# A change to a kernel

A Trainium2 kernel in raw Bass. Each change is traced through the code before it is run; then its result is given, and at the end why.

## The inputs

From the reference program:

~~~python
kernel_name = 'mk_gnn_resnorm_d1_gnn_r64_a62aba'
_drawn_inputs = setup_inputs
def setup_inputs(seed: int=0):
    np.random.seed(seed)
    _w = jnp.asarray
    def _rec_inputs():
        import jax
        import jax.numpy as jnp
        _gk = jax.random.key(seed)
        x = -0.0003713 + 1 * jax.random.normal(jax.random.fold_in(_gk, 1), (100000, 128), jnp.float32)
        src = jax.random.randint(jax.random.fold_in(_gk, 2), (50000,), 0, 100000, jnp.int32)
        dst = jnp.minimum((100000 * jax.random.uniform(jax.random.fold_in(_gk, 3), (50000,)) ** 2.0).astype(jnp.int32), 99999)
        _o = jnp.argsort(dst, stable=True)
        src = src[_o]
        dst = dst[_o]
        edge_attr_64 = 0.000155561 + 1.00019 * jax.random.normal(jax.random.fold_in(_gk, 11), (50000, 64), jnp.float32)
        return (x, src, dst, edge_attr_64)
    x, src, dst, edge_attr_64 = _rec_inputs()
    def _L0_gnn_setup():
        import jax, jax.numpy as jnp
        import numpy as np
        N, E, D, ED = (100000, 9375, 128, 64)
        RMS_EPS = 1.1920929e-07
        DEG_POWER = 0.5
        key = jax.random.key(seed)
        ks = jax.random.split(key, 12)
        s = 0.05
        return {'x': jax.random.normal(ks[0], (N, D), jnp.float32), 'edge_index': jax.random.randint(ks[1], (2, E), 0, N, jnp.int32), 'edge_attr': jax.random.normal(ks[2], (E, ED), jnp.float32), 'W1n': jax.random.normal(ks[3], (D, D), jnp.float32) * s, 'b1n': jnp.zeros((D,), jnp.float32), 'W2n': jax.random.normal(ks[4], (D, D), jnp.float32) * s, 'b2n': jnp.zeros((D,), jnp.float32), 'W1e': jax.random.normal(ks[5], (ED, D), jnp.float32) * s, 'b1e': jnp.zeros((D,), jnp.float32), 'W2e': jax.random.normal(ks[6], (D, D), jnp.float32) * s, 'b2e': jnp.zeros((D,), jnp.float32), 'gin_eps': jnp.float32(0.0), 'rms_w': jnp.ones((D,), jnp.float32)}
    _L0_gnn_all = _L0_gnn_setup()
    _L0_gnn_in = {k: v for k, v in _L0_gnn_all.items() if k in ('W1n', 'b1n', 'W2n', 'b2n', 'W1e', 'b1e', 'W2e', 'b2e', 'gin_eps', 'rms_w')}
    del _L0_gnn_all
    return {'x': x, 'src': src, 'dst': dst, 'edge_attr_64': edge_attr_64, 'L0_gnn_W1n': _L0_gnn_in['W1n'], 'L0_gnn_b1n': _L0_gnn_in['b1n'], 'L0_gnn_W2n': _L0_gnn_in['W2n'], 'L0_gnn_b2n': _L0_gnn_in['b2n'], 'L0_gnn_W1e': _L0_gnn_in['W1e'], 'L0_gnn_b1e': _L0_gnn_in['b1e'], 'L0_gnn_W2e': _L0_gnn_in['W2e'], 'L0_gnn_b2e': _L0_gnn_in['b2e'], 'L0_gnn_gin_eps': _L0_gnn_in['gin_eps'], 'L0_gnn_rms_w': _L0_gnn_in['rms_w']}
def setup_inputs(seed=0):
    import zlib
    import numpy as np
    out = dict(_drawn_inputs(seed))
    spreads = {'L0_gnn_b1n': (0.0, 0.413),
     'L0_gnn_b2n': (0.0, 0.1),
     'L0_gnn_b1e': (0.0, 2.0),
     'L0_gnn_b2e': (0.0, 2.0),
     'L0_gnn_rms_w': (1.0, 0.2)}
    factors = {'edge_attr_64': 6.833, 'L0_gnn_W1e': 6.826, 'L0_gnn_W2e': 5.415}
    for name, (base, spread) in spreads.items():
        noise = np.random.default_rng([zlib.crc32(name.encode()), seed]).standard_normal(out[name].shape)
        drawn = base * np.exp(spread * noise) if base else spread * noise
        out[name] = jnp.asarray(drawn.astype(out[name].dtype))
    for name, factor in factors.items():
        out[name] = (out[name] * factor).astype(out[name].dtype)
    return out
~~~

## The kernel

This version passes the check below. Parts that the changes do not touch are left out, as marked.

~~~python
import concourse.bass as bass
from concourse import mybir
from contextlib import ExitStack
class Count:
    def __init__(self, i, per, base, first=1):
        self.i, self.per, self.base, self.first = i, per, base, first
    def __add__(self, k):
        return Count(self.i, self.per, self.base + k, self.first)
    def __sub__(self, k):
        return Count(self.i, self.per, self.base - k, self.first)
    def __mul__(self, k):
        return Count(self.i, self.per * k, self.base * k, self.first)
    def __floordiv__(self, k):
        assert self.per % k == 0
        return Count(self.i, self.per // k, self.base // k, self.first)
    def value(self):
        return self.i * self.per + self.base if self.base >= 0 else self.i * self.per - -self.base
def build(nc, x, src, dst, edge_attr, W1n, b1n, W2n, b2n, W1e, b1e, W2e, b2e, gin_eps, rms_w, out):
    f32 = mybir.dt.float32
    bf16 = mybir.dt.bfloat16
    f16 = mybir.dt.float16
    i32 = mybir.dt.int32
    ALU = mybir.AluOpType
    ACT = mybir.ActivationFunctionType
    P = 128
    N, D = x.shape
    E, ED = edge_attr.shape
    RMS_EPS = 1.1920929e-07
    EPS_FLOOR = 1e-12
    LN_EPS = 1e-05
    TB = 4
    W = TB * P
    T = -(-E // P)
    BATCHES = -(-T // TB)
    BATCHES += BATCHES % 2
    CW = BATCHES * TB
    LAST_P = E - (P - 1) * T
    FIN_B, FIN_J = (T - 1) // TB, (T - 1) % TB
    assert 0 < LAST_P < T and FIN_B == BATCHES - 1 and FIN_J < TB - 1
    NO_NODE = 2 * N
    XS = 40
    HQ = 4
    SR = 4
    EB = 4
    DR = 4
    TEMPS = 8
    DRAIN = 7
    XN_FREE = 20
    ROWS = (P - 1) // 16 * 16
    SKIP = 1000000.0
    BIG = 65536.0
    HIGH = -(-N // P)
    HIGH += HIGH % 2
    HCH = -(-HIGH // P)
    DIGIT = 2048
    assert E < 65504 and (N + P) * 2 < 2 ** 24
    NPP = N // P
    NREM = N - NPP * P
    BN = 16
    SPB = BN // TB
    BLOCKS = -(-(NPP + 1) // BN)
    LASTC = NPP - (BLOCKS - 1) * BN
    assert 0 < LASTC < BN
    STEPS = SPB * BLOCKS
    XR, AR = 4, 4
    RR, ZR = 4, 16
    OUT_LAG = 6
    agg_d = nc.dram_tensor("agg_scratch", (N + P, D), f32)
    agg_rows = agg_d[:, :]
    with ExitStack() as ctx:
        def sb(name, shape, dt=f32):
            return ctx.enter_context(nc.sbuf_tensor(name, shape, dt))
        def sem(name):
            return ctx.enter_context(nc.semaphore(name))
        def sems(name, n):
            return [sem(f"{name}{i}") for i in range(n)]
        ident = sb("ident", [P, P])
        iota_i = sb("iota_i", [P, HIGH], i32)
        iota_h = sb("iota_h", [P, HIGH], f16)
        high_i = sb("high_i", [P, HCH], i32)
        high_no = sb("high_no", [P, HCH])
        ones_b = sb("ones_b", [P, P], bf16)
        ident_h = sb("ident_h", [P, P], f16)
# ... lines 84 to 97 left out
        bias_p = sb("bias_p", [3, 3, 2, D], bf16)
        bias = sb("bias", [P, 2, TB, D], bf16)
        persistent, early = ctx, ctx.enter_context(ExitStack())
        def sb(name, shape, dt=f32):
            return early.enter_context(nc.sbuf_tensor(name, shape, dt))
        xs = sb("xs", [P, XS, TB, D])
        src_x = sb("src_x", [P, CW], i32)
# ... lines 105 to 140 left out
        def sb(name, shape, dt=f32):
            return counting.enter_context(nc.sbuf_tensor(name, shape, dt))
# ... lines 143 to 150 left out
        def sb(name, shape, dt=f32):
            return summing.enter_context(nc.sbuf_tensor(name, shape, dt))
# ... lines 153 to 155 left out
        cnt_i = sb("cnt_i", [P, HCH * P], i32)
        digit_i = sb("digit_i", [P, 2, HCH * P], i32)
        summing.close()
        def sb(name, shape, dt=f32):
            return early.enter_context(nc.sbuf_tensor(name, shape, dt))
        picked = sb("picked", [P, TB, 2, P])
        eaT = sb("eaT", [ED, 2, W])
        he = sb("he", [P, 2, W])
        msg = sb("msg", [P, 2, TB, D])
        sums = sb("sums", [P, 2, TB, D])
        scaled = sb("scaled", [P, SR, TB, D])
        early.close()
        def sb(name, shape, dt=f32):
            return persistent.enter_context(nc.sbuf_tensor(name, shape, dt))
        res = sb("res", [P, RR, TB, D])
        on = sb("on", [P, 2, BN, D])
        cT = sb("cT", [P, 2, W])
        hn = sb("hn", [P, 2, W])
        xsc = sb("xsc", [P, 2, TB, D])
        xn = sb("xn", [P, XR, BN, D])
        ag = sb("ag", [P, AR, BN, D])
        z = sb("z", [P, ZR, TB, D])
        squares = sb("squares", [P, 4, TB, D])
        ssq = sb("ssq", [P, 4, BN])
        rms = sb("rms", [P, 4, TB])
        stats = sb("stats", [P, 2, BN, 6])
        mean2 = sb("mean2", [P, 2, BN])
        apart2 = sb("apart2", [P, 2, BN])
        within = sb("within", [P, 2, BN])
        between = sb("between", [P, 2, BN])
        total = sb("total", [P, 2, BN])
        variance = sb("variance", [P, 2, BN])
        spread = sb("spread", [P, 2, BN])
        neg_mean = sb("neg_mean", [P, 4, BN])
        offset = sb("offset", [P, 4, BN])
        rstd = sb("rstd", [P, 4, BN])
        ps = [ctx.enter_context(nc.psum_tensor(f"bank{i}", [P, 512], f32)) for i in range(8)]
        src_padded = sem("src_padded")
# ... lines 194 to 202 left out
        zero_set = sem("zero_set")
        agg_zeroed = sems("agg_zeroed", 1)
        dchain = sem("dchain")
        bias_ready = sem("bias_ready")
# ... lines 207 to 225 left out
        lists_ready = sem("lists_ready")
        ea_in = sems("ea_in", 2)
        xs_in = sems("xs_in", XS)
        highq_ready = sem("highq_ready")
        picks_ready = sem("picks_ready")
# ... lines 231 to 238 left out
        eaT_ready = sem("eaT_ready")
        h_done = sem("h_done")
        h_ready = sem("h_ready")
        m_done = sem("m_done")
        msg_ready = sem("msg_ready")
        weighed = sem("weighed")
        summed = sem("summed")
        scaled_ready = sem("scaled_ready")
        scattered = sems("scattered", SR)
        fin_summed = sem("fin_summed")
        fin_scaled = sem("fin_scaled")
        fin_added = sem("fin_added")
        xn_in = sems("xn_in", XR)
        ag_in = sems("ag_in", AR)
        ag_first = sems("ag_first", SPB)
        out_sent = sems("out_sent", 2)
        cT_done = sem("cT_done")
        cT_ready = sem("cT_ready")
        hn_done = sem("hn_done")
        hn_ready = sem("hn_ready")
        o_done = sem("o_done")
        w_set = sem("w_set")
        res_ready = sem("res_ready")
        ssq_ready = sem("ssq_ready")
        rms_ready = sem("rms_ready")
        xsc_ready = sem("xsc_ready")
        q_ready = sem("q_ready")
        z_ready = sem("z_ready")
        stats_ready = sem("stats_ready")
        parts_ready = sem("parts_ready")
        between_ready = sem("between_ready")
        total_ready = sem("total_ready")
        variance_ready = sem("variance_ready")
        mean_ready = sem("mean_ready")
        spread_ready = sem("spread_ready")
        rstd_ready = sem("rstd_ready")
        fin_ready = sem("fin_ready")
        fin_last = sem("fin_last")
        offset_ready = sem("offset_ready")
        sp_passed = sem("sp_passed")
        pool_passed = sem("pool_passed")
        pe_passed = sem("pe_passed")
        block = ctx.enter_context(nc.Block())
        def at(n):
            return n.value() if isinstance(n, Count) else n
        def need(eng, s, value):
            if isinstance(value, Count):
                assert value.per * value.first + value.base > 0
            if not (isinstance(value, int) and value <= 0):
                eng.wait_ge(s, at(value))
        def apart(eng, passed):
            eng.sem_inc(passed, 1)
        def run(eng, total, unroll, step, tail=0, head=1, peel=0, begin=0):
            rounds = total // unroll - peel
            for n in range(begin, head * unroll):
                step(n, n % unroll)
            with eng.Fori(head, rounds) as i:
                for u in range(unroll):
                    step(Count(i, unroll, u, head), u)
            for n in range(rounds * unroll, total + tail):
                step(n, n % unroll)
        def live(n, total):
            return not isinstance(n, int) or 0 <= n < total
        def block_loads(B, ring):
            return (B // ring + 1 + (isinstance(B, int) and B == BLOCKS - 1)) * 16
        def ag_landed(B, slot):
            return block_loads(B, AR) - 16 * (slot == 0)
        def place(n, u):
            return n // SPB, (u // SPB) % XR, (u // SPB) % AR, (u % SPB) * TB
        ZERO_FIRST = 8
        ZERO_AHEAD = len(agg_zeroed)
        ZERO_DMAS = BLOCKS + 2
        EA_TAIL = BATCHES - LAST_P // (EB * TB) * EB
        WEIGHTS = 8
        def ea_rows(b):
            return max(0, min(EB * TB, LAST_P - b * EB * TB))
        def ea_dmas(b):
            return 1 if ea_rows(b) == EB * TB else 3 if ea_rows(b) else 2
        def ea_loaded(b):
            if isinstance(b, Count):
                return (b // (2 * EB) + 1) * 16
            return 16 * sum(ea_dmas(k) for k in range(b // EB % 2, b // EB + 1, 2))
        def plain(b):
            return min(TB, T - 1 - b * TB)
        x_main = x[0:NPP * P, :].rearrange("(p i) d -> p i d", p=P)
        ag_main = agg_d[0:NPP * P, :].rearrange("(p i) d -> p i d", p=P)
        out_main = out[0:NPP * P, :].rearrange("(p i) d -> p i d", p=P)
        @block.sync
        def _(sp):
            sp.dma_start(src_x[:, 0:LAST_P], bass.AP(src.tensor, 0, [[T, P], [1, LAST_P]])).then_inc(src_in, 16)
            sp.wait_ge(src_padded, 1)
            sp.dma_start(src_x[0:ROWS, LAST_P:T], bass.AP(src.tensor, LAST_P, [[T, ROWS], [1, T - LAST_P]])
                         ).then_inc(src_in, 16)
            sp.dma_start(src_x[ROWS:P - 1, LAST_P:T],
                         bass.AP(src.tensor, ROWS * T + LAST_P, [[T, P - 1 - ROWS], [1, T - LAST_P]])).then_inc(src_in, 16)
            sp.wait_ge(zero_set, 1)
            def zero(first, last):
                for k in range(first, min(last, BLOCKS)):
                    c, w = k * BN, min(BN, NPP - k * BN)
                    need(sp, agg_zeroed[k % ZERO_AHEAD], 16 * (k // ZERO_AHEAD))
                    sp.dma_start(ag_main[:, c:c + w, :], zeros[:, 0:w, :]).then_inc(agg_zeroed[k % ZERO_AHEAD], 16)
            zero(0, 2)
            for o, i in ((w1e[:, :], W1e), (w2e[:, :], W2e), (w1n[:, :], W1n), (w2n[:, :], W2n),
# ... lines 342 to 344 left out
                         (eps1[:, :], gin_eps.rearrange("(o d) -> o d", o=1).partition_broadcast(P))):
                sp.dma_start(o, i).then_inc(wts_in, 16)
            for lo, hi in ((1, 1 + ROWS), (1 + ROWS, P)):
                sp.dma_start(dst_x[lo:hi, 0:1], bass.AP(dst.tensor, lo * T - 1, [[T, hi - lo], [1, 1]]),
                             allow_slow_non_contiguous=True).then_inc(before_in, 16)
            for k, b2 in ((0, b2e), (1, b2n)):
                sp.dma_start(bias_r[:, k, :], b2.rearrange("(o d) -> o d", o=1).partition_broadcast(3)).then_inc(bias_in, 16)
            zero(2, ZERO_FIRST)
            def edge_loads(b):
                s, first, w, v = b % 2, b * EB * TB, min(EB * TB, T - b * EB * TB), ea_rows(b)
                def rows(lo, hi, n):
                    sp.dma_start(ea[lo:hi, s, 0:n, :].rearrange("p t d -> p (t d)"),
                                 bass.AP(edge_attr.tensor, (lo * T + first) * ED, [[T * ED, hi - lo], [1, n * ED]])
                                 ).then_inc(ea_in[s], 16)
                need(sp, eaT_done, (b - 1) * EB)
                if v == EB * TB:
                    rows(0, P, EB * TB)
                else:
                    rows(0, ROWS, w)
                    rows(ROWS, P - 1, w)
                    if v:
                        rows(P - 1, P, v)
            for b in range(2):
                edge_loads(b)
            zero(ZERO_FIRST, BLOCKS)
            sp.dma_start(agg_d[NPP * P:N, :], zeros[0:NREM, 0, :]).then_inc(agg_zeroed[BLOCKS % ZERO_AHEAD], 16)
            sp.dma_start(agg_d[N:N + P, :], zeros[:, 0, :]).then_inc(agg_zeroed[(BLOCKS + 1) % ZERO_AHEAD], 16)
            for b in range(2, -(-BATCHES // EB)):
                edge_loads(b)
            def load_block(tile, slot, whole, view, B, landed):
                if isinstance(B, int) and B == BLOCKS - 1:
                    sp.dma_start(tile[:, slot, 0:LASTC, :], view[:, B * BN:NPP, :]).then_inc(landed, 16)
                    sp.dma_start(tile[0:NREM, slot, LASTC, :], whole[NPP * P:N, :]).then_inc(landed, 16)
                else:
                    sp.dma_start(tile[:, slot, :, :], view[:, bass.ds(at(B * BN), BN), :]).then_inc(landed, 16)
            sp.wait_ge(msg_ready, BATCHES - XN_FREE)
            for B in range(XR):
                load_block(xn, B, x, x_main, B, xn_in[B])
            sp.wait_ge(fin_added, 16)
            for h in range(SPB):
                sp.dma_start(ag[:, 0, h * TB:(h + 1) * TB, :], ag_main[:, h * TB:(h + 1) * TB, :]).then_inc(ag_first[h], 16)
            def node_block(B, u):
                if live(B, BLOCKS):
                    if not isinstance(B, int) or B > 0:
                        need(sp, cT_done, (B - AR + 1) * SPB)
                        load_block(ag, u % AR, agg_d, ag_main, B, ag_in[u % AR])
                    if not isinstance(B, int) or B >= XR:
                        sp.wait_ge(xsc_ready, at((B - XR + 1) * SPB))
                        load_block(xn, u % XR, x, x_main, B, xn_in[u % XR])
                C, o = B - OUT_LAG, (u - OUT_LAG) % 2
                if live(C, BLOCKS):
                    need(sp, fin_ready, (C + 1) * SPB)
                    need(sp, fin_last, (C + 1) * SPB)
                    if isinstance(C, int) and C == BLOCKS - 1:
                        sp.dma_start(out_main[:, C * BN:NPP, :], on[:, o, 0:LASTC, :]).then_inc(out_sent[o], 16)
                        sp.dma_start(out[NPP * P:N, :], on[0:NREM, o, LASTC, :]).then_inc(out_sent[o], 16)
                    else:
                        sp.dma_start(out_main[:, bass.ds(at(C * BN), BN), :], on[:, o, :, :]).then_inc(out_sent[o], 16)
            run(sp, BLOCKS, XR, node_block, tail=OUT_LAG, head=2)
            for o in range(2):
                blocks = len(range(o, BLOCKS, 2))
                sp.wait_ge(out_sent[o], 16 * (blocks + int((BLOCKS - 1) % 2 == o)))
        @block.gpsimd
        def _(pool):
            pool.memset(src_x[:, LAST_P:CW], 0).then_inc(src_padded, 1)
            pool.memset(ident[:, :], 0.0).then_inc(consts, 1)
            pool.memset(low_m[:, :], 1.0).then_inc(consts, 1)
            pool.memset(up_m[:, :], 1.0).then_inc(consts, 1)
            pool.iota(iota_i[:, :], pattern=[[1, HIGH]], base=0, channel_multiplier=0).then_inc(consts, 1)
            pool.wait_ge(consts, 3)
            pool.affine_select(out=ident[:, :], in_=ident[:, :], compare_op=ALU.not_equal, fill=1.0, base=0,
                               pattern=[[-1, P]], channel_multiplier=1).then_inc(ident_s, 1)
            pool.iota(high_i[:, :], pattern=[[P, HCH]], base=0, channel_multiplier=1).then_inc(consts, 1)
            pool.iota(gidx_i[:, :], pattern=[[1, T]], base=1, channel_multiplier=T).then_inc(consts, 1)
            pool.iota(fin_no_i[:, :], pattern=[[1, 1]], base=N, channel_multiplier=1).then_inc(consts, 1)
            pool.affine_select(out=low_m[:, :], in_=low_m[:, :], compare_op=ALU.is_gt, fill=0.0, base=0,
                               pattern=[[-1, P]], channel_multiplier=1).then_inc(consts, 1)
# ... lines 422 to 424 left out
            def gather(t):
                b, j = t // TB, t % TB
                if b == XS - TEMPS and j == 0:
                    pool.wait_ge(lists_ready, 1)
                if b >= XS and j == 0:
                    pool.wait_ge(msg_ready, b - XS + 1)
                pool.indirect_dma_start(out=xs[:, b % XS, j, :], out_offset=None, in_=x,
                                        in_offset=bass.IndirectOffsetOnAxis(ap=src_x[:, t:t + 1], axis=0)
                                        ).then_inc(xs_in[b % XS], 16)
            def scatter(t):
                b, j = t // TB, t % TB
                pool.wait_ge(scaled_ready, t + 1)
                pool.indirect_dma_start(out=agg_rows,
                                        out_offset=bass.IndirectOffsetOnAxis(ap=sca_i[:, t:t + 1], axis=0),
                                        in_=scaled[:, b % SR, j, :], in_offset=None,
                                        bounds_check=N - 1, oob_is_err=False).then_inc(scattered[b % SR], 16)
# ... lines 441 to 444 left out
            for k in range(ZERO_AHEAD):
                pool.wait_ge(agg_zeroed[k], 16 * len(range(k, ZERO_DMAS, ZERO_AHEAD)))
            beside = T - 1 - DRAIN * TB
            for t in range(T - 1):
# ... lines 449 to 455 left out
            pool.indirect_dma_start(out=agg_rows, out_offset=bass.IndirectOffsetOnAxis(ap=fin_i[:, 0:1], axis=0),
                                    in_=scaled[:, FIN_B % SR, FIN_J, :], in_offset=None, bounds_check=N + P - 1,
                                    oob_is_err=True, compute_op=ALU.add).then_inc(fin_added, 16)
            def node_step(n, u):
                m, s = n - 6, (u - 6) % 4
                if live(m, STEPS):
                    _, xsl, _, h = place(m, u - 6)
                    pool.wait_ge(rms_ready, at(m + 1))
                    need(pool, z_ready, m - 1)
                    apart(pool, pool_passed)
                    for j in range(TB):
                        last = pool.tensor_scalar(xsc[:, s % 2, j, :], xn[:, xsl, h + j, :], rms[:, s, j:j + 1], 1.0,
                                                  ALU.mult, ALU.mult)
                    last.then_inc(xsc_ready, 1)
                m, v = n - 18, (u - 18) % ZR
                if live(m, STEPS):
                    B, o, h = m // SPB, ((u - 18) // SPB) % 2, ((u - 18) % SPB) * TB
                    if h == 0:
                        pool.wait_ge(mean_ready, at(B + 1))
                        pool.wait_ge(rstd_ready, at(B + 1))
                        need(pool, out_sent[o], B // 2 * 16)
                        apart(pool, pool_passed)
                    for j in range(TB - 1):
                        last = pool.tensor_scalar(on[:, o, h + j, :], z[:, v, j, :],
                                                  neg_mean[:, v // SPB, h + j:h + j + 1],
                                                  rstd[:, v // SPB, h + j:h + j + 1], ALU.add, ALU.mult)
                    last.then_inc(fin_ready, 1)
            run(pool, STEPS, SPB * XR, node_step, tail=18, head=2)
        @block.scalar
        def _(act):
            act.dma_start(dst_x[:, 1:LAST_P + 1], bass.AP(dst.tensor, 0, [[T, P], [1, LAST_P]])).then_inc(dst_in, 16)
            act.wait_ge(dst_padded, 1)
            act.dma_start(dst_x[0:ROWS, LAST_P + 1:T + 2],
                          bass.AP(dst.tensor, LAST_P, [[T, ROWS], [1, T + 1 - LAST_P]])).then_inc(dst_in, 16)
            act.dma_start(dst_x[ROWS:P - 1, LAST_P + 1:T + 2],
                          bass.AP(dst.tensor, ROWS * T + LAST_P, [[T, P - 1 - ROWS], [1, T + 1 - LAST_P]])
                          ).then_inc(dst_in, 16)
            act.wait_ge(consts, 4)
            act.activation(iota_h[:, :], iota_i[:, :], ACT.Copy).then_inc(iota_set, 1)
            act.wait_ge(ident_s, 1)
            act.activation(ident_h[:, :], ident[:, :], ACT.Copy).then_inc(ident_hot, 1)
            act.wait_ge(src_parts, 1)
            act.activation(src_hi[:, :], src_hi_i[:, :], ACT.Copy).then_inc(src_cols, 1)
# ... lines 499 to 501 left out
            def spread_high(b, q):
                act.wait_ge(high_spread, at(b + 1))
                need(act, picks_ready, b - HQ + 1)
                act.activation(highq[:, q, :], ps[2][:, :], ACT.Copy).then_inc(highq_ready, 1)
# ... lines 506 to 509 left out
            def count_step(b, u):
                s = u % 2
                need(act, counted, b - 1)
                for j in range(TB):
                    act.activation(steps[:, s, j, :], iota_h[:, 0:P], ACT.Sign,
                                   bias=dst_step[:, bass.ds(at(b * TB + j), 1)]).then_inc(steps_ready, 1)
            run(act, BATCHES, 2, count_step)
            act.wait_ge(dst_in, 48)
            act.wait_ge(before_in, 32)
# ... lines 519 to 522 left out
            def edge_step(b, u):
# ... lines 524 to 538 left out
                if live(b, BATCHES):
                    act.wait_ge(h_done, at(b + 1))
                    need(act, m_done, b - 1)
                    act.activation(he[:, u % 2, :], ps[3][:, :], ACT.Relu, bias=b1e_c[:, 0:1]).then_inc(h_ready, 1)
                m, r = b - 2, (u - 2) % 2
                if live(m, BATCHES):
# ... lines 545 to 555 left out
            act.wait_ge(wts_in, 16 * WEIGHTS)
            run(act, BATCHES, SR, edge_step, tail=5, head=3, peel=1)
            act.wait_ge(fin_summed, 1)
            act.activation(scaled[:, FIN_B % SR, FIN_J, :], ps[2][:, 0:D], ACT.Copy, scale=fin_dd[:, 0:1]
                           ).then_inc(fin_scaled, 1)
            def node_step(n, u):
                k, c = (n - 16) // SPB, ((u - 16) // SPB) % 4
                if u % SPB == 0 and live(k, BLOCKS):
                    act.wait_ge(variance_ready, at(k + 1))
                    need(act, rstd_ready, k - 1)
                    act.activation(spread[:, c % 2, :], variance[:, c % 2, :], ACT.Sqrt, bias=ln_eps[:, 0:1],
                                   scale=1.0 / D).then_inc(spread_ready, 1)
                m, v, s = n - 6, (u - 6) % ZR, (u - 6) % 4
                if live(m, STEPS):
                    act.wait_ge(ssq_ready, at(m + 1))
                    need(act, xsc_ready, m - 3)
                    act.activation(rms[:, s, :], ssq[:, v // SPB, s * TB:s * TB + TB], ACT.Sqrt, bias=rms_eps[:, 0:1],
                                   scale=1.0 / D).then_inc(rms_ready, 1)
                m, s = n - 2, (u - 2) % 2
                if live(m, STEPS):
                    act.wait_ge(cT_done, at(m + 1))
                    need(act, hn_done, m - 1)
                    act.activation(cT[:, s, :], ps[s][:, :], ACT.Copy).then_inc(cT_ready, 1)
                m, s = n - 3, (u - 3) % 2
                if live(m, STEPS):
                    act.wait_ge(hn_done, at(m + 1))
                    need(act, o_done, m - 1)
                    act.activation(hn[:, s, :], ps[2 + s][:, :], ACT.Relu, bias=b1n_c[:, 0:1]).then_inc(hn_ready, 1)
                m, v, s = n - 5, (u - 5) % ZR, (u - 5) % 4
                if live(m, STEPS):
                    act.wait_ge(res_ready, at(m + 1))
                    if s == 0:
                        need(act, variance_ready, m // SPB - 3)
                    for j in range(TB):
                        last = act.activation(squares[:, s, j, :], res[:, s, j, :], ACT.Square,
                                              accum_out=ssq[:, v // SPB, s * TB + j:s * TB + j + 1])
                    last.then_inc(ssq_ready, 1)
                m, v = n - 20, (u - 20) % ZR
                if live(m, STEPS):
                    B, o, h = m // SPB, ((u - 20) // SPB) % 2, ((u - 20) % SPB) * TB + TB - 1
                    act.wait_ge(offset_ready, at(B + 1))
                    if h < TB:
                        need(act, out_sent[o], B // 2 * 16)
                    act.activation(on[:, o, h, :], z[:, v, TB - 1, :], ACT.Identity, bias=offset[:, v // SPB, h:h + 1],
                                   scale=rstd[:, v // SPB, h:h + 1]).then_inc(fin_last, 1)
            run(act, STEPS, SPB * XR, node_step, tail=20, head=2)
        @block.vector
        def _(dve):
            done = [0]
            def link(ins):
                done[0] += 1
                ins.then_inc(dchain, 1)
                dve.wait_ge(dchain, done[0])
            dve.memset(dst_x[:, LAST_P + 1:T + 2], NO_NODE)
            dve.memset(dst_x[:, 0:1], NO_NODE).then_inc(dst_padded, 1)
            dve.memset(zeros[:, :, :], 0.0).then_inc(zero_set, 1)
            dve.memset(dst_hi[:, T:CW], 4.0 * HIGH)
            dve.memset(dst_step[:, T:CW], 0.0)
            dve.memset(rms_eps[:, :], RMS_EPS)
            link(dve.memset(ln_eps[:, :], LN_EPS * RMS_EPS))
            dve.wait_ge(dst_in, 48)
            dve.tensor_scalar(hi_i[:, :], dst_x[:, 1:T + 1], 7, None, ALU.arith_shift_right)
            link(dve.tensor_scalar(lo_i[:, :], dst_x[:, 1:T + 1], P - 1, None, ALU.bitwise_and))
            dve.tensor_copy(dst_hi[:, 0:T], hi_i[:, :])
            dve.tensor_scalar(dst_step[:, 0:T], lo_i[:, :], -1.0, 0.5, ALU.mult, ALU.add).then_inc(dst_cols, 1)
            dve.wait_ge(src_in, 48)
            dve.tensor_scalar(src_hi_i[:, :], src_x[:, :], 7, None, ALU.arith_shift_right)
# ... lines 623 to 625 left out
            def count_step(b, u):
                s = u % 2
                need(dve, counted, b - 1)
                for j in range(TB):
                    dve.tensor_scalar(oh_hi[:, s, j, :], iota_h[:, :], dst_hi[:, bass.ds(at(b * TB + j), 1)], None,
                                      ALU.is_equal).then_inc(high_hot, 1)
            run(dve, BATCHES, 2, count_step)
            dve.wait_ge(consts, 10)
            dve.tensor_copy(high_no[:, :], high_i[:, :])
            dve.memset(bias[:, :, :, :], 0.0)
            dve.tensor_copy(fin_no[:, :], fin_no_i[:, :])
            dve.wait_ge(bias_in, 32)
# ... lines 638 to 651 left out
            def pick_column(s, q, c):
                return dve.tensor_scalar(picks[:, s, c, :], highq[:, q, :], high_no[:, c:c + 1], None, ALU.is_equal)
            def pick_columns(b):
                dve.wait_ge(highq_ready, b + 1)
                for c in range(HCH):
                    last = pick_column(b % 2, b % HQ, c)
                last.then_inc(picks_ready, 1)
# ... lines 659 to 718 left out
            dve.tensor_scalar(dd[:, :], dd[:, :], eps_inv[:, 0:1], None, ALU.mult)
            dve.tensor_scalar(fin_dd[:, :], fin_dd[:, :], eps_inv[:, 0:1], None, ALU.mult).then_inc(dd_scaled, 1)
            dve.wait_ge(src_cols, 2)
            def degree(b, j):
                if j == 0:
                    dve.wait_ge(first_counted, b + 1)
                    need(dve, ds_ready, b - DR + 1)
                if j == TB // 2:
                    dve.wait_ge(second_counted, b + 1)
                bank, c = ps[j // (TB // 2)], j % (TB // 2) * 2 * P
                return dve.scalar_tensor_tensor(picked[:, j, :, :], iota_h[:, 0:P].unsqueeze(1).to_broadcast([P, 2, P]),
                                                src_lo[:, b * TB + j:b * TB + j + 1],
                                                bank[:, c:c + 2 * P].rearrange("p (d l) -> p d l", l=P),
                                                ALU.is_equal, ALU.mult, accum_out=deg[:, b % DR, j:j + 1])
            def floor_degrees(b):
                dve.wait_ge(deg_picked, b + 1)
                dve.tensor_scalar(deg[:, b % DR, :], deg[:, b % DR, :], 1.0, None, ALU.max).then_inc(deg_floored, 1)
            def invert_degrees(b):
                dve.wait_ge(deg_floored, b + 1)
                dve.reciprocal(deg[:, b % DR, :], deg[:, b % DR, :]).then_inc(deg_ready, 1)
            def sum_tile(b, j):
                s, t = b % 2, b * TB + j
                if j == 0:
                    dve.wait_ge(weighed, b + 1)
                    need(dve, scaled_ready, (b - 1) * TB)
                need(dve, summed, t)
                dve.scalar_tensor_tensor(sums[:, s, j, :], sums[:, (s - (j == 0)) % 2, (j - 1) % TB, :],
                                         cont[:, t:t + 1], ps[6 + s][:, j * P:(j + 1) * P],
                                         ALU.mult, ALU.add).then_inc(summed, 1)
            def messages(b):
                s = b % 2
                short = 16 * (TB - 1 - FIN_J) if b == FIN_B else 0
                dve.wait_ge(xs_in[b % XS], (b // XS + 1) * 16 * TB - short)
                dve.wait_ge(m_done, b + 1)
                need(dve, weighed, b - 1)
                dve.tensor_tensor(msg[:, s, :, :].rearrange("p j d -> p (j d)"), ps[4 + s][:, :],
                                  xs[:, b % XS, :, :].rearrange("p j d -> p (j d)"), ALU.add).then_inc(msg_ready, 1)
            for b in range(BATCHES + 4):
                picking, found, mixed, adding = b + 1 < BATCHES, 0 <= b - 1 < BATCHES, 0 <= b - 2 < BATCHES, b >= 4
# ... lines 758 to 785 left out
            dve.wait_ge(w_set, 1)
            def node_step(n, u):
                m, s = n - 4, (u - 4) % RR
                if live(m, STEPS):
# ... lines 790 to 793 left out
                    dve.tensor_tensor(res[:, s, :, :].rearrange("p j d -> p (j d)"), ps[4 + s % 2][:, :],
                                      xn[:, xsl, h:h + TB, :].rearrange("p j d -> p (j d)"),
                                      ALU.add).then_inc(res_ready, 1)
                k, c = (n - 12) // SPB, ((u - 12) // SPB) % 2
                if u % SPB == 0 and live(k, BLOCKS):
# ... lines 799 to 811 left out
                if live(m, STEPS):
                    dve.wait_ge(res_ready, at(m + 1))
                    need(dve, z_ready, m)
                    dve.tensor_tensor(ps[7][:, :], res[:, s, :, :].rearrange("p j d -> p (j d)"), ps[6][:, :],
                                      ALU.mult).then_inc(q_ready, 1)
                k, c = (n - 13) // SPB, ((u - 13) // SPB) % 4
                if u % SPB == 1 and live(k, BLOCKS):
                    dve.wait_ge(parts_ready, at(k + 1))
                    dve.scalar_tensor_tensor(between[:, c % 2, :], apart2[:, c % 2, :], 32.0, apart2[:, c % 2, :],
                                             ALU.mult, ALU.mult).then_inc(between_ready, 1)
                    need(dve, fin_ready, (k - 3) * SPB)
                    dve.tensor_scalar(neg_mean[:, c, :], mean2[:, c % 2, :], -0.5, None, ALU.mult
                                      ).then_inc(mean_ready, 1)
                k, c = (n - 14) // SPB, ((u - 14) // SPB) % 2
                if u % SPB == 2 and live(k, BLOCKS):
                    dve.wait_ge(between_ready, at(k + 1))
                    dve.tensor_tensor(total[:, c, :], between[:, c, :], within[:, c, :], ALU.add
                                      ).then_inc(total_ready, 1)
                k, c = (n - 15) // SPB, ((u - 15) // SPB) % 4
                if u % SPB == 3 and live(k, BLOCKS):
                    dve.wait_ge(total_ready, at(k + 1))
                    need(dve, spread_ready, k - 1)
                    dve.scalar_tensor_tensor(variance[:, c % 2, :], ssq[:, c, :], LN_EPS, total[:, c % 2, :],
                                             ALU.mult, ALU.add).then_inc(variance_ready, 1)
                k, c = (n - 17) // SPB, ((u - 17) // SPB) % 4
                if u % SPB == 1 and live(k, BLOCKS):
                    dve.wait_ge(spread_ready, at(k + 1))
                    need(dve, fin_last, (k - 3) * SPB)
                    dve.reciprocal(rstd[:, c, :], spread[:, c % 2, :]).then_inc(rstd_ready, 1)
                k, c = (n - 18) // SPB, ((u - 18) // SPB) % 4
                if u % SPB == 2 and live(k, BLOCKS):
                    dve.wait_ge(rstd_ready, at(k + 1))
                    dve.tensor_tensor(offset[:, c, :], neg_mean[:, c, :], rstd[:, c, :], ALU.mult
                                      ).then_inc(offset_ready, 1)
                m, v = n - 7, (u - 7) % ZR
                if live(m, STEPS):
                    dve.wait_ge(xsc_ready, at(m + 1))
                    dve.wait_ge(q_ready, at(m + 1))
                    need(dve, fin_ready, m - ZR + 1)
                    need(dve, fin_last, m - ZR + 1)
                    dve.tensor_tensor(z[:, v, :, :].rearrange("p j d -> p (j d)"), ps[7][:, :],
                                      xsc[:, v % 2, :, :].rearrange("p j d -> p (j d)"), ALU.add).then_inc(z_ready, 1)
            run(dve, STEPS, SPB * XR, node_step, tail=18, head=2)
        @block.tensor
        def _(pe):
            pe.wait_ge(ident_s, 1)
            pe.wait_ge(src_cols, 1)
            for j in range(TB):
                last = pe.transpose(ps[2][0:BATCHES, j * P:(j + 1) * P],
                                    src_hi[:, :].rearrange("p (b j) -> p j b", j=TB)[:, j, :], ident[:, :])
            last.then_inc(high_turned, 1)
            pe.wait_ge(high_ready, 1)
            pe.wait_ge(ident_hot, 1)
            def spread_high(b):
                need(pe, highq_ready, b)
                pe.matmul(ps[2][:, :], ident_h[0:BATCHES, bass.ds(at(b), 1)].to_broadcast([BATCHES, P]), high_b[:, :],
                          start=True, stop=True).then_inc(high_spread, 1)
            for b in range(2):
                spread_high(b)
            def count_step(b, u):
                s = u % 2
                for j in range(TB):
                    pe.wait_ge(high_hot, at(b * TB + j + 1))
                    pe.wait_ge(steps_ready, at(b * TB + j + 1))
                    first = isinstance(b, int) and b == 0 and j == 0
                    end = isinstance(b, int) and b == BATCHES - 1 and j == TB - 1
                    pe.matmul(ps[0][:, :], steps[:, s, j, :], oh_hi[:, s, j, 0:512], start=first, stop=end)
                    last = pe.matmul(ps[1][:, 0:HIGH - 512], steps[:, s, j, :], oh_hi[:, s, j, 512:HIGH],
                                     start=first, stop=end)
                last.then_inc(counted, 1)
            run(pe, BATCHES, 2, count_step, peel=1)
            pe.wait_ge(cnt_ready, 1)
            for c in range(HCH):
# ... lines 885 to 889 left out
            def pick_counts(b, s, half):
                pe.wait_ge(picks_ready, at(b + 1))
                need(pe, deg_picked if half else first_picked, b)
                for j in range(TB // 2):
                    e = (half * TB // 2 + j) * P
                    for c in range(HCH):
                        last = pe.matmul(ps[half][:, j * 2 * P:(j + 1) * 2 * P], picks[:, s, c, e:e + P],
                                         digits[:, c, :, :].rearrange("p d l -> p (d l)"), start=c == 0,
                                         stop=c == HCH - 1)
                last.then_inc(second_counted if half else first_counted, 1)
            def edge_step(b, u):
                s, r = u % 2, (u - 1) % 2
                if live(b, BATCHES):
                    pe.wait_ge(ea_in[u // EB % 2], at(ea_loaded(b)))
                    need(pe, eaT_ready, b)
                    pe.wait_ge(highq_ready, at(b + 2) if live(b + 1, BATCHES) else BATCHES)
                    apart(pe, pe_passed)
                    for j in range(TB):
# ... lines 908 to 935 left out
            pe.matmul(ps[2][:, 0:D], same[:, :], sums[:, FIN_B % 2, FIN_J, :], start=True, stop=True
                      ).then_inc(fin_summed, 1)
            def node_step(n, u):
                m, s = n - 4, (u - 4) % 2
                if live(m, STEPS):
# ... lines 941 to 949 left out
                if live(m, STEPS):
                    B, xsl, asl, h = place(m, u - 1)
                    pe.wait_ge(xn_in[xsl], at(block_loads(B, XR)))
                    need(pe, cT_ready, m - 1)
                    for j in range(TB):
# ... lines 955 to 970 left out
_INS = ['x', 'src', 'dst', 'edge_attr_64', 'L0_gnn_W1n', 'L0_gnn_b1n', 'L0_gnn_W2n', 'L0_gnn_b2n', 'L0_gnn_W1e',
        'L0_gnn_b1e', 'L0_gnn_W2e', 'L0_gnn_b2e', 'L0_gnn_gin_eps', 'L0_gnn_rms_w']
def kernel(**inputs):
# ... lines 974 to 979 left out
    for name in _INS:
# ... lines 981 to 983 left out
        args.append(nc.dram_tensor(f"in_{name}", a.shape, _mybir.dt.from_np(a.dtype), kind="ExternalInput").ap())
    out = nc.dram_tensor("out_0", arrays["in_x"].shape, _mybir.dt.float32, kind="ExternalOutput").ap()
# ... lines 986 to 989 left out
~~~

## The check

Each version is built for the chip and then run in the instruction-level simulator with its race detector on. The run must end, and the outputs must be finite and agree with the reference within bounds. A version can fail by a data race, a semaphore race, a deadlock, NaN or inf, wrong values, a read of memory that it has not written, or a refusal by the build. The simulator fills memory that was never written with NaN and refuses most reads of bytes that still belong to an earlier tile.

## Change 1, to the kernel above

~~~diff
--- before.py
+++ after.py
@@ -65,6 +65,8 @@
     XR, AR = 4, 4
     RR, ZR = 4, 16
     OUT_LAG = 6
+    OR = 4
+    SPLIT = BLOCKS - 4
     agg_d = nc.dram_tensor("agg_scratch", (N + P, D), f32)
     agg_rows = agg_d[:, :]
     with ExitStack() as ctx:
@@ -168,7 +170,7 @@
         def sb(name, shape, dt=f32):
             return persistent.enter_context(nc.sbuf_tensor(name, shape, dt))
         res = sb("res", [P, RR, TB, D])
-        on = sb("on", [P, 2, BN, D])
+        on = sb("on", [P, OR, BN, D])
         cT = sb("cT", [P, 2, W])
         hn = sb("hn", [P, 2, W])
         xsc = sb("xsc", [P, 2, TB, D])
@@ -251,7 +253,7 @@
         xn_in = sems("xn_in", XR)
         ag_in = sems("ag_in", AR)
         ag_first = sems("ag_first", SPB)
-        out_sent = sems("out_sent", 2)
+        out_sent = sems("out_sent", OR)
         cT_done = sem("cT_done")
         cT_ready = sem("cT_ready")
         hn_done = sem("hn_done")
@@ -275,6 +277,7 @@
         fin_ready = sem("fin_ready")
         fin_last = sem("fin_last")
         offset_ready = sem("offset_ready")
+        fin_dve = sem("fin_dve")
         sp_passed = sem("sp_passed")
         pool_passed = sem("pool_passed")
         pe_passed = sem("pe_passed")
@@ -391,19 +394,25 @@
                     if not isinstance(B, int) or B >= XR:
                         sp.wait_ge(xsc_ready, at((B - XR + 1) * SPB))
                         load_block(xn, u % XR, x, x_main, B, xn_in[u % XR])
-                C, o = B - OUT_LAG, (u - OUT_LAG) % 2
+                C, o = B - OUT_LAG, (u - OUT_LAG) % OR
                 if live(C, BLOCKS):
-                    need(sp, fin_ready, (C + 1) * SPB)
-                    need(sp, fin_last, (C + 1) * SPB)
                     if isinstance(C, int) and C == BLOCKS - 1:
-                        sp.dma_start(out_main[:, C * BN:NPP, :], on[:, o, 0:LASTC, :]).then_inc(out_sent[o], 16)
+                        for k in range(SPB):
+                            c, w = k * TB, min(TB, LASTC - k * TB)
+                            sp.wait_ge(fin_ready, C * SPB + k + 1)
+                            sp.wait_ge(fin_dve, k + 1)
+                            sp.wait_ge(fin_last, C * SPB + min(k + 1, SPB - 1))
+                            sp.dma_start(out_main[:, C * BN + c:C * BN + c + w, :], on[:, o, c:c + w, :]
+                                         ).then_inc(out_sent[o], 16)
                         sp.dma_start(out[NPP * P:N, :], on[0:NREM, o, LASTC, :]).then_inc(out_sent[o], 16)
                     else:
+                        need(sp, fin_ready, (C + 1) * SPB)
+                        need(sp, fin_last, (C + 1) * SPB)
                         sp.dma_start(out_main[:, bass.ds(at(C * BN), BN), :], on[:, o, :, :]).then_inc(out_sent[o], 16)
             run(sp, BLOCKS, XR, node_block, tail=OUT_LAG, head=2)
-            for o in range(2):
-                blocks = len(range(o, BLOCKS, 2))
-                sp.wait_ge(out_sent[o], 16 * (blocks + int((BLOCKS - 1) % 2 == o)))
+            for o in range(OR):
+                blocks = len(range(o, BLOCKS, OR))
+                sp.wait_ge(out_sent[o], 16 * (blocks + SPB * int((BLOCKS - 1) % OR == o)))
         @block.gpsimd
         def _(pool):
             pool.memset(src_x[:, LAST_P:CW], 0).then_inc(src_padded, 1)
@@ -469,18 +478,19 @@
                     last.then_inc(xsc_ready, 1)
                 m, v = n - 18, (u - 18) % ZR
                 if live(m, STEPS):
-                    B, o, h = m // SPB, ((u - 18) // SPB) % 2, ((u - 18) % SPB) * TB
+                    B, o, h = m // SPB, ((u - 18) // SPB) % OR, ((u - 18) % SPB) * TB
+                    share = TB - 1 if not isinstance(B, int) or B < SPLIT else 2 if B < BLOCKS - 1 else 1
                     if h == 0:
                         pool.wait_ge(mean_ready, at(B + 1))
                         pool.wait_ge(rstd_ready, at(B + 1))
-                        need(pool, out_sent[o], B // 2 * 16)
+                        need(pool, out_sent[o], B // OR * 16)
                         apart(pool, pool_passed)
-                    for j in range(TB - 1):
+                    for j in range(share):
                         last = pool.tensor_scalar(on[:, o, h + j, :], z[:, v, j, :],
                                                   neg_mean[:, v // SPB, h + j:h + j + 1],
                                                   rstd[:, v // SPB, h + j:h + j + 1], ALU.add, ALU.mult)
                     last.then_inc(fin_ready, 1)
-            run(pool, STEPS, SPB * XR, node_step, tail=18, head=2)
+            run(pool, STEPS, SPB * XR, node_step, tail=18, head=3)
         @block.scalar
         def _(act):
             act.dma_start(dst_x[:, 1:LAST_P + 1], bass.AP(dst.tensor, 0, [[T, P], [1, LAST_P]])).then_inc(dst_in, 16)
@@ -592,13 +602,18 @@
                     last.then_inc(ssq_ready, 1)
                 m, v = n - 20, (u - 20) % ZR
                 if live(m, STEPS):
-                    B, o, h = m // SPB, ((u - 20) // SPB) % 2, ((u - 20) % SPB) * TB + TB - 1
+                    B, o, h = m // SPB, ((u - 20) // SPB) % OR, ((u - 20) % SPB) * TB
+                    share = 1 if not isinstance(B, int) or B < SPLIT else 2 if m < STEPS - 1 else 0
                     act.wait_ge(offset_ready, at(B + 1))
-                    if h < TB:
-                        need(act, out_sent[o], B // 2 * 16)
-                    act.activation(on[:, o, h, :], z[:, v, TB - 1, :], ACT.Identity, bias=offset[:, v // SPB, h:h + 1],
-                                   scale=rstd[:, v // SPB, h:h + 1]).then_inc(fin_last, 1)
-            run(act, STEPS, SPB * XR, node_step, tail=20, head=2)
+                    if h == 0:
+                        need(act, out_sent[o], B // OR * 16)
+                    for j in range(TB - share, TB):
+                        last = act.activation(on[:, o, h + j, :], z[:, v, j, :], ACT.Identity,
+                                              bias=offset[:, v // SPB, h + j:h + j + 1],
+                                              scale=rstd[:, v // SPB, h + j:h + j + 1])
+                    if share:
+                        last.then_inc(fin_last, 1)
+            run(act, STEPS, SPB * XR, node_step, tail=20, head=3)
         @block.vector
         def _(dve):
             done = [0]
@@ -851,6 +866,13 @@
                     need(dve, fin_last, m - ZR + 1)
                     dve.tensor_tensor(z[:, v, :, :].rearrange("p j d -> p (j d)"), ps[7][:, :],
                                       xsc[:, v % 2, :, :].rearrange("p j d -> p (j d)"), ALU.add).then_inc(z_ready, 1)
+                m, v = n - 18, (u - 18) % ZR
+                if isinstance(m, int) and (BLOCKS - 1) * SPB <= m < STEPS:
+                    B, o, h = m // SPB, ((u - 18) // SPB) % OR, ((u - 18) % SPB) * TB
+                    dve.wait_ge(rstd_ready, B + 1)
+                    need(dve, out_sent[o], B // OR * 16)
+                    dve.tensor_scalar(on[:, o, h + 1, :], z[:, v, 1, :], neg_mean[:, v // SPB, h + 1:h + 2],
+                                      rstd[:, v // SPB, h + 1:h + 2], ALU.add, ALU.mult).then_inc(fin_dve, 1)
             run(dve, STEPS, SPB * XR, node_step, tail=18, head=2)
         @block.tensor
         def _(pe):
~~~

### Trace

1. The diff, hunk by hunk.
 - Constants: `OR = 4` and `SPLIT = BLOCKS - 4` are added.
 - `on` goes from `[P, 2, BN, D]` to `[P, OR, BN, D]`, which lengthens a tile in the late SBUF region.
 - `out_sent` grows from 2 to 4 semaphores, and `fin_dve` is new.
 - SP: the output slot is taken modulo 4, the last block is sent in four parts plus the remainder, and the final waits change.
 - Pool: slot modulo 4, `share` of 3, 2 or 1 columns, wait `B // OR * 16`, head 3.
 - Act: slot modulo 4, `share` of 1, 2 or 0, head 3.
 - DVE: a new `tensor_scalar` for column 1 of each step of the last block, which increments `fin_dve`.

2. Sizes. N = 100000 gives NPP = 781 and NREM = 32. BLOCKS = ceil(782/16) = 49, LASTC = 781 - 768 = 13, STEPS = 196, SPLIT = 45. E = 50000 gives T = 391 and BATCHES = 98.

3. Slots and counts of `out_sent`. Block 48 uses slot 0, whose earlier blocks 0, 4, ..., 44 are 12 DMAs, so 192. `B // OR * 16` is 48 // 4 * 16 = 192, which matches. The last block adds 4 + 1 = 5 DMAs. The final wait is 16 * (13 + 4) = 272 = 16 * 17, and 12 + 5 = 17. Slots 1 to 3 have 12 DMAs each and wait for 192. These counts close.

4. Does head 3 satisfy the assertion in `need`? For Act with h == 0 and u = 0, (0-20)//4 = -5 and -5//4 = -2, so the value is 16i - 32. At i = 3 it is 16, which is positive; at i = 2 it would have been 0. For Pool, u = 2, 6, 10 and 14 give base -16 and 32 at i = 3. The loop covers n = 48..191, then integers from 192. Pool's looped m reaches 173, block 43, and Act's reaches 171, block 42. Both are below 45, so the Count branch gives the right share.

5. Are all columns written? Blocks up to 44: Pool 0-2, Act 3. Blocks 45-47: Pool 0-1, Act 2-3. Block 48: Pool 0, DVE 1, Act 2-3 for m = 192..194, none for m = 195. Step 195 needs only columns 12 and 13, which are Pool's column 0 and DVE's column 1. `fin_last` ends at 195; SP's last wait is 192 + min(4, 3) = 195. `fin_dve` reaches 4. No increment is missing.

6. The new DVE instruction at n = 210..213. `rstd` for block 48 is written at n = 209, and `dve.wait_ge(rstd_ready, B + 1)` waits for 49. At n = 210, u = 2 and v = 0, so the scalar slot is 0, which agrees with block 48. `offset` reads `neg_mean` behind the same wait on the same engine. The chain from `z` to the statistics lies in partly left out lines. Operands are fp32 SBUF tiles, with two fp32 `[P, 1]` scalars, which the Trainium skill's Vector page permits when they share a dtype.
 The wait on `out_sent[0] >= 192` is repeated at n = 211 to 213, when a part of block 48 may be in flight. Its first use already ordered all 12 older DMAs, and the part is issued only after `fin_dve` reaches 1. The value cannot be met by different increments first.

7. Can the output wait form a cycle? Block 44 is sent at SP's B = 50 after `fin_ready` and `fin_last` reach 180. Those come from Pool n = 197 and Act n = 199, neither of which needs DVE n = 210. Act's block 48 needs `offset_ready` 49, issued before the new instruction. No cycle appears.

8. The longer `on` moves everything allocated after it. Which early bytes does each late tile now cover? `xs` is the first tile in `early`. After `early.close()`, `res` is the first tile allocated in its place, so both start at the same offset, taken as 0 here. `xs` holds 40 slots of 4 * 128 * 4 = 2048 bytes: bytes 0 to 81920. `src_x` follows, 392 * 4 = 1568 bytes.

9. Old layout: `res` 0-8192, `on` 8192-24576, `cT` to 28672, `hn` to 32768, `xsc` to 36864, `xn` 36864-69632. 36864 / 2048 is exactly 18.
 New layout: `on` 8192-40960, `cT` to 45056, `hn` to 49152, `xsc` to 53248, `xn` 53248-86016. Its four slots of 8192 bytes start at 53248, 61440, 69632 and 77824.

10. Which `xs` slots are free when `xn` is loaded? SP does `sp.wait_ge(msg_ready, BATCHES - XN_FREE)`, which is 98 - 20 = 78, so batches 0 to 77 are consumed. By this wait alone, batches 78 to 97 may still be to be read, in slots 78 % 40 = 38, 39, and then 0 to 17. Free slots by this wait are 18 to 37, bytes 36864 to 77824.
 The old `xn` at 36864-69632 fits, and its start equals the first free byte, which confirms the shared base. The new slots 0 to 2 end at 77824 and fit. Slot 3 covers 77824-86016: `xs` slots 38 and 39, `src_x`, and bytes of what follows.

11. Is slot 3 protected by another wait? The loop is `for B in range(XR): load_block(xn, B, x, x_main, B, xn_in[B])`, and `load_block` holds no wait. The DMA for B = 3 is issued after `msg_ready` reaches 78. DVE's `messages(78)` reads `xs[:, 38, :, :]` and `messages(79)` reads slot 39. Their waits are `xs_in`, `m_done` and `weighed`; none involves the SP load. The wait for `msg_ready` 78 by itself does not order the write after these reads.
 Batch 78's gather needs only `msg_ready` 39, and its landing is awaited by `messages(78)`, past SP's threshold. `src_x`, read by gathers up to t = 389 and by other code, sits in the same write.

12. The other moved tiles: the first `ag` loads wait for `fin_added`, at the end of the edge phase, so they meet no pending message reads. Space: the late tiles sum to about 162,496 bytes, and the full persistent total is partly left out; the printed persistent tiles add about 9 KiB, which points to no overflow.

13. Weighing. The output split, counts and new DVE operation close. The growth of `on` pushes `xn` slot 3 by 16384 bytes into `xs` slots 38 and 39 while `XN_FREE` stays at 20. If nothing else orders this overlap, wrong gathered features would be its consequence. The forecast is that the detector reports a data race between SP's load of `xn` slot 3 and the edge phase's accesses of `xs`.

Verdict before the run: it fails with a data race (chance of passing: 4 in 100).

### Result

The version read memory that it had not written, or went out of bounds.

~~~text
RuntimeError: Attempt to read data for sbuf tensor src_x (id: 30) accessed memory that's potentially conflicting with
  - xn (line 171, 
~~~

## Trying a fix

Steps 10 and 11 found it: `xn` slot 3, bytes 77824 to 86016, covers `src_x` at 81920, the tensor in the message, which is cut after "xn (line 171,". A repair must keep `xn` within 36864 to 77824; allocating it before `cT` does so without delaying loads.

~~~diff
--- before.py
+++ after.py
@@ -172,8 +172,8 @@
         res = sb("res", [P, RR, TB, D])
         on = sb("on", [P, OR, BN, D])
+        xn = sb("xn", [P, XR, BN, D])
         cT = sb("cT", [P, 2, W])
         hn = sb("hn", [P, 2, W])
         xsc = sb("xsc", [P, 2, TB, D])
-        xn = sb("xn", [P, XR, BN, D])
         ag = sb("ag", [P, AR, BN, D])
         z = sb("z", [P, ZR, TB, D])
~~~

`xn` now covers bytes 40960 to 73728, `xs` slots 20 to 35, whose last batches 60 to 75 are consumed at `msg_ready` 78. `cT`, `hn` and `xsc` move over slots 36 to 39 and `src_x`; their first writes likely follow the `ag` loads, hence `fin_added`. The total space is unchanged and the output counts close. The remaining risk is an ordering in left-out lines that the first fault hid. Chance of passing: 88 in 100.

The patched version passed the check.

The pass confirms that `xn` directly after `on` removes the refusal, and the patch cures the overlap with every output hunk kept; it was not run on a chip. "A repair must keep `xn` within 36864 to 77824" is too strong: loading slot 3 after the last edge-phase access to its bytes would also do. That the first writes of `cT`, `hn` and `xsc` "likely follow the `ag` loads" rests on left-out lines.

## Why change 1 failed

The rule: a tile laid over closed tiles may be written only after the last access to the bytes it covers. It follows from `early.close()`, which frees the space and orders nothing. Before the change the place of `xn` matched `XN_FREE`, so its first loads covered only consumed slots of `xs`.

A chip could be harmed (not run): by the code, nothing orders the slot 3 load against the last gathers' reads of `src_x`.

The trace in hindsight. The forecast kind of failure was wrong, although steps 8 to 11 found the misplaced tile and its bytes. Step 13 went wrong: it forecast "a data race between SP's load of `xn` slot 3 and the edge phase's accesses of `xs`". It looked only at the wait for `msg_ready` 78 and missed that SP's `edge_loads(24)` had already waited for `eaT_done` 92, behind which `messages(78)` and `messages(79)` are complete.

Two differently named tiles share bytes here, so a refused read was the competing outcome to weigh. Step 10 had placed `src_x` inside slot 3 and step 11 named its gathers, but both treated that as a side remark. The printed `gather` reads `src_x` with no wait tied to the `xn` load, which made it a candidate for the first report.

Step 11's "gathers up to t = 389" is one short: in `messages`, `short` is 16 for batch 97, so that batch waits for three gathers, t = 388 to 390. The byte counts of steps 9 and 10 recount correctly. The byte overlap with `xs` that step 13 ranked first is real in the code; the patched `xn` ends at 73728 and so does not reach slots 38 and 39.

To carry over. When a tile grows in a region that reuses closed tiles' bytes, recompute the byte range of that tile and of each later one, and compare it with the bytes whose last access is ordered before its first write. If it covers another live tile, weigh a refused read of that tile beside a data race.
